# A change to a kernel

A Trainium2 kernel in raw Bass. Each change is traced through the code before it is run; then its result is given, and at the end why.

## The inputs

From the reference program:

~~~python
kernel_name = 'mk_gnn_preln_d4_gnn_r16_9cd523'
~~~

The reference program's inputs, by name, type and shape:

~~~text
x: float32 [625, 512]
src: int32 [20000]
dst: int32 [20000]
edge_weight: float32 [20000]
node_vec1: float32 [625, 1]
L0_gnn_W_conv: float32 [512, 128]
L0_gnn_b_conv: float32 [128]
L0_gnn_W_lin: float32 [128, 512]
L0_gnn_b_lin: float32 [512]
L1_gnn_W_l: float32 [512, 512]
L1_gnn_W_r: float32 [512, 512]
L1_gnn_b: float32 [512]
L2_gnn_f_w1: float32 [64, 16]
L2_gnn_f_b1: float32 [16]
L2_gnn_f_w2: float32 [16, 16]
L2_gnn_f_b2: float32 [16]
L2_gnn_s1_w: float32 [4, 16, 512]
L2_gnn_s1_b: float32 [4, 512]
L2_gnn_b1_w: float32 [4, 16, 512]
L2_gnn_b1_b: float32 [4, 512]
L2_gnn_wq: float32 [4, 512, 512]
L2_gnn_bq: float32 [4, 512]
L2_gnn_wk: float32 [4, 512, 512]
L2_gnn_bk: float32 [4, 512]
L2_gnn_wv: float32 [4, 512, 512]
L2_gnn_bv: float32 [4, 512]
L2_gnn_wo: float32 [4, 512, 512]
L2_gnn_bo: float32 [4, 512]
L2_gnn_s2_w: float32 [4, 16, 512]
L2_gnn_s2_b: float32 [4, 512]
L2_gnn_b2_w: float32 [4, 16, 512]
L2_gnn_b2_b: float32 [4, 512]
L2_gnn_m_w1: float32 [4, 512, 512]
L2_gnn_m_b1: float32 [4, 512]
L2_gnn_m_w2: float32 [4, 512, 512]
L2_gnn_m_b2: float32 [4, 512]
L3_gnn_W_f: float32 [512, 4, 64]
L3_gnn_att_src_f: float32 [4, 64]
L3_gnn_att_dst_f: float32 [4, 64]
L3_gnn_bias_f: float32 [256]
L3_gnn_W_b: float32 [512, 4, 64]
L3_gnn_att_src_b: float32 [4, 64]
L3_gnn_att_dst_b: float32 [4, 64]
L3_gnn_bias_b: float32 [256]
L3_gnn_W_fuse: float32 [512, 512]
L3_gnn_b_fuse: float32 [512]
L3_gnn_bn_gamma: float32 [512]
L3_gnn_bn_beta: float32 [512]
~~~

## The kernel

This version passes the check below. Parts that the changes do not touch are left out, as marked.

~~~python
from contextlib import ExitStack
import numpy as np
import concourse.bass as bass
from concourse import mybir
F32 = mybir.dt.float32
F32R = mybir.dt.float32r
BF16 = mybir.dt.bfloat16
F16 = mybir.dt.float16
I32 = mybir.dt.int32
ALU = mybir.AluOpType
ACT = mybir.ActivationFunctionType
AX = mybir.AxisListType
P = 128
N = 625
NT = (N + P - 1) // P
NP = NT * P
TAIL = N - (NT - 1) * P
HALF = NP // 2
D = 512
KT = D // P
# ... lines 21 to 27 left out
BLOCKS = 4
HEADS = 4
DH = D // HEADS
L3H = 4
L3C = D // (2 * L3H)
# ... lines 33 to 36 left out
NOEDGE = -1e30
RING = 6
STAGE = 2
LAG = 3
PRE_BIG = ["src", "w", "base", "dst", "vec", "z1", "cond"] + [f"l0_{t}" for t in range(NT)]
MID_BIG = ["agg"] + [f"l1_{t}" for t in range(NT)]
# ... lines 43 to 61 stand in the diff
L3_BIG = ([f"l3_{t}" for t in range(NT)] + [f"mt{t}" for t in range(NT)] + ["as"]
          + [f"am{j}" for j in range(NJ)] + ["vt"]
          + ["vb0"] + sum([[f"vb{j + 1}", f"va{j}"] if j < NJ - 1 else [f"va{j}"] for j in range(NJ)], [])
          + [f"x{k}" for k in range(KT)] + [f"f{o}" for o in range(KT)])
PRE_ROW = ["brow", "deg"] + [f"h{t}" for t in range(NT)] + [f"o{t}" for t in range(NT)]
MID_ROW = [f"z{t}" for t in range(NT)] + sum([[f"r{t}", f"a{t}"] for t in range(NT)], [])
BLOCK_ROW = [f"wo{t}" for t in range(NT)] + [f"m2_{t}" for t in range(NT)]
L3_ROW = [f"H{t}" for t in range(NT)] + [f"P{j}" for j in range(NJ)] + [f"y{t}" for t in range(NT)]
NBIG, NROW = 3, 2
BIG0 = {n: i for i, n in enumerate(PRE_BIG + MID_BIG)}
BIGB = len(BIG0)
BIGBLK = {n: BIGB + i for i, n in enumerate(BLOCK_BIG)}
BIG3 = {n: BIGB + BLOCKS * len(BLOCK_BIG) + i for i, n in enumerate(L3_BIG)}
ROW0 = {n: i for i, n in enumerate(PRE_ROW + MID_ROW)}
ROWB = len(ROW0)
ROWBLK = {n: ROWB + i for i, n in enumerate(BLOCK_ROW)}
ROW3 = {n: ROWB + BLOCKS * len(BLOCK_ROW) + i for i, n in enumerate(L3_ROW)}
assert len(BLOCK_BIG) % NBIG == 0 and len(BLOCK_ROW) % NROW == 0
Q_CONV, Q_LIN, Q_L, Q_R = 0, 1, 2, 2 + KT
RING_BLK = 2 + 2 * KT
PERBLK = 6 * KT
VECS = 3 * BLOCKS * KT + 4 * KT + 1
RING_L3 = RING_BLK + BLOCKS * PERBLK
S_COND = RING_BLK
S_BLK = S_COND + 4
S_PERBLK = PERBLK + 4
S_L3 = S_BLK + BLOCKS * S_PERBLK
assert PERBLK % RING == 0 and S_PERBLK % STAGE == 0
WQ, WK, WV, WO, W1, W2 = (KT * i for i in range(6))
LN_L1, LN_IN, LN_BLK = NT, 2 * NT, 3 * NT
LN_L3 = LN_BLK + NT + BLOCKS * 2 * NT
XN_L3 = LN_BLK + BLOCKS * 2 * NT
def wide(ap640):
    return ap640.rearrange("p (h n) -> p h n", h=2)
def build(nc, a, out):
    ctx = ExitStack()
    with ctx:
# ... lines 99 to 110 left out
        raw = sb("raw", [P, STAGE, D], F32)
        condw = sb("condw", [P, 4, D], F32R)
        condT = sb("condT", [P, NP], F32R)
        bias = sb("bias", [P, 3, D], F32)
# ... lines 115 to 151 left out
        bqk = cols[:, 0:3 * BLOCKS * KT].rearrange("p (i n) -> p i n", i=3)
# ... lines 153 to 156 left out
        yT = arena3[:, 0:2 * KT * NP].rearrange("p (s k n) -> p s k n", s=2, k=KT)
        pT = arena3[:, :].rearrange("p (s k n) -> p s k n", s=2, k=NT)
        qT = arena1[:, 0:2 * HEADS * NP].rearrange("p (s k n) -> p s k n", s=2, k=HEADS)
        kT = arena1[:, 2 * HEADS * NP:4 * HEADS * NP].rearrange("p (s k n) -> p s k n", s=2, k=HEADS)
# ... lines 161 to 172 left out
        rbuf = acc[:, 4 * NP:6 * NP].rearrange("p (b n) -> p b n", b=2)
# ... lines 174 to 190 left out
        def bwide(u):
            return big[u % NBIG][:, :, 0:HALF]
        def bflat(u):
            return big[u % NBIG][:, :, :].rearrange("p h n -> p (h n)")[:, 0:NP]
        def brow(u):
            return row[u % NROW][:, :]
        big_full = sem("big_full")
        big_read = sem("big_read")
        row_full = sem("row_full")
        row_read = sem("row_read")
        raw_ld = [sem(f"raw_ld{i}") for i in range(STAGE)]
        split_done = sem("split_done")
# ... lines 203 to 237 left out
        eps_up = sem("eps_up")
        rstd_up = sem("rstd_up")
        xn_up = sem("xn_up")
        z_up = sem("z_up")
        y1_up = sem("y1_up")
        yhi_up = sem("yhi_up")
# ... lines 244 to 246 left out
        xb_up = sem("xb_up")
# ... lines 248 to 263 left out
        hhi_up = sem("hhi_up")
        hlo_up = sem("hlo_up")
        shi_up = sem("shi_up")
        clo1_up = sem("clo1_up")
# ... lines 268 to 288 left out
        def ld_count(n):
            dmas = {S_COND + i: 5 for i in range(4)}
            for b in range(BLOCKS):
                dmas |= {S_BLK + b * S_PERBLK + PERBLK + i: 5 for i in range(4)}
            return sum(16 * dmas.get(i, 1) for i in range(n % STAGE, n + 1, STAGE))
        LD_PERBLK = ld_count(S_BLK + S_PERBLK) - ld_count(S_BLK)
        def ringpart(m):
            return ringw[:, m % RING, 0, :], ringw[:, m % RING, 1, :]
        def wait_apart(eng, semaphore, value):
            eng.wait_ge(semaphore, value)
            if not isinstance(value, int):
                eng.nop(nofuse=True)
        block = ctx.enter_context(nc.Block())
        def item_used(eng, n):
            j, st = divmod(n, NT)
            if st < NT - 1:
# ... lines 305 to 324 stand in the diff
                    g.wait_ge(e_up, j * (NT - 1) + st + 1)
                else:
                    g.wait_ge(big_read, BIG3[f"va{j}"] + 1)
                m = mask[:, st, :] if j < L3H else maskT[:, st, :]
                g.tensor_tensor(ebuf[n % 3], ebuf[n % 3], m, ALU.add).then_inc(em_up, 1)
            for o in range(KT):
                g.wait_ge(bn_up, 3 * o + 3)
# ... lines 332 to 348 stand in the diff
                act.wait_ge(em_up, n + 1)
                act.activation(ebuf[n % 3], ebuf[n % 3], ACT.Exp, bias=l3s[:, 4, st, j:j + 1]).then_inc(p_up, 1)
            for k in range(KT):
                act.wait_ge(big_full, BIG3[f"x{k}"] + 1)
                act.activation(combT[:, 0, k, :], bflat(BIG3[f"x{k}"]), ACT.Identity, bias=l3col[:, 0, k:k + 1]).then_inc(comb_hi_up, 1)
            for o in range(KT):
                act.wait_ge(sh_up, 3 * o + 3)
                act.activation(fT[:, o, :], fT[:, o, :], ACT.Relu, bias=bnc[:, 3, o:o + 1], scale=bnc[:, 2, o:o + 1]).then_inc(fn_up, 1)
        def pe_l3(pe, turn_norm):
# ... lines 358 to 360 left out
            for t in range(NT):
                u = BIG3[f"mt{t}"]
                free_big(pe, u)
                for st in range(NT):
                    ins = pe.transpose(bflat(u)[:, st * P:(st + 1) * P], mask[:, st, t * P:(t + 1) * P], ident[:, :])
                ins.then_inc(big_full, 1)
            pe.wait_ge(split_done, S_L3 + KT)
            for t in range(NT):
                u = ROW3[f"H{t}"]
# ... lines 370 to 376 left out
                ins.then_inc(row_full, 1)
# ... lines 378 to 400 left out
            for n in range(NJ * NT):
# ... lines 402 to 409 left out
                ins.then_inc(*((p_used, 1) if st < NT - 1 else (row_full, 1)))
# ... lines 411 to 414 left out
            for k in range(KT):
                u = BIG3[f"x{k}"]
                free_big(pe, u)
                pe.wait_ge(row_read, ROW3[f"P{NJ - 1}"] + 1)
# ... lines 419 to 421 left out
            for o in range(KT):
# ... lines 423 to 425 left out
                pe.wait_ge(split_done, S_L3 + KT + o + 1)
                wide_mm(pe, u, sum([parts(wcol(RING_L3 + KT + o, k), both(combT, k)) for k in range(KT)], [])).then_inc(big_full, 1)
            pe.wait_ge(fn_up, KT)
            for t in range(NT):
# ... lines 430 to 433 left out
                ins.then_inc(row_full, 1)
        def dve_l3(dve, tile_stats, relu_norm, step):
# ... lines 436 to 500 left out
            for n in range(NJ * NT):
# ... lines 502 to 510 left out
                ins = dve.scalar_tensor_tensor(wide(ebuf[n % 3]), bwide(u), l3s[:, 3, st, j:j + 1], wide(vbrow[j % 2]), ALU.add, ALU.max)
# ... lines 512 to 515 left out
            for k in range(KT):
                dve.wait_ge(comb_hi_up, k + 1)
                dve.scalar_tensor_tensor(combT[:, 1, k, :], bflat(BIG3[f"x{k}"]), l3col[:, 0, k:k + 1], f32(combT[:, 0, k, :]),
                                         ALU.add, ALU.subtract).then_inc(big_read, 1)
            for o in range(KT):
                u = BIG3[f"f{o}"]
                dve.wait_ge(big_full, u + 1)
                dve.tensor_scalar(wide(fT[:, o, :]), bwide(u), l3col[:, 1, o:o + 1], None, ALU.add).then_inc(big_read, 1)
# ... lines 524 to 534 left out
                dve.tensor_tensor(bnc[:, 3, o:o + 1], l3col[:, 3, o:o + 1], bnc[:, 3, o:o + 1], ALU.subtract).then_inc(sh_up, 1)
            for t in range(NT):
                u = ROW3[f"y{t}"]
                dve.wait_ge(row_full, u + 1)
                dve.tensor_tensor(x[:, t, :], x[:, t, :], brow(u), ALU.add).then_inc(row_read, 1)
        def finish(sp):
            for t in range(NT):
                sp.wait_ge(row_read, ROW3[f"y{t}"] + 1)
                rows = TAIL if t == NT - 1 else P
                sp.dma_start(out[t * P:t * P + rows, :], x[0:rows, t, :]).then_inc(stored, 16)
            sp.wait_ge(stored, 16 * NT)
        @block.sync
        def _(sp):
            sp.wait_ge(e_clear, 2)
            full = (NG - 1) * GROUP
            for i, lst in enumerate((a["src"], a["dst"], a["edge_weight"])):
                to = edge[:, i, :] if i == 2 else edge[:, i, :].bitcast(I32)
                sp.dma_start(to[0:NG - 1, :], lst[0:full].rearrange("(g e) -> g e", e=GROUP)).then_inc(e_ld, 16)
                sp.dma_start(to[NG - 1:NG, 0:ELAST], lst[full:E].rearrange("(o e) -> o e", o=1)).then_inc(e_ld, 16)
# ... lines 554 to 559 left out
            def stage(n, src, it=0):
                if n >= STAGE:
                    sp.wait_ge(split_done, n - STAGE + 1 + it * S_PERBLK)
                to = raw[:, n % STAGE, :]
                if len(src.shape) == 3:
                    to = to.rearrange("p (k c) -> p k c", k=src.shape[1])
                sp.dma_start(to, src).then_inc(raw_ld[n % STAGE], 16)
            def stage_cond(n, w, b, it=0):
                sp.wait_ge(split_done, n - STAGE + 1 + it * S_PERBLK)
                for i in range(4):
                    sp.dma_start(raw[32 * i:32 * i + C16, n % STAGE, :], w).then_inc(raw_ld[n % STAGE], 16)
                sp.dma_start(raw[C16:P:32, n % STAGE, :], b.unsqueeze(0).broadcast_to([4, D])).then_inc(raw_ld[n % STAGE], 16)
# ... lines 572 to 575 left out
            by_col = {WQ: a["L2_gnn_wq"], WK: a["L2_gnn_wk"], W1: a["L2_gnn_m_w1"]}
            by_row = {WV: a["L2_gnn_wv"], WO: a["L2_gnn_wo"], W2: a["L2_gnn_m_w2"]}
# ... lines 578 to 583 left out
            with sp.Fori(0, BLOCKS) as it:
                for i, (w, b) in enumerate(conds):
                    stage_cond(S_COND + i, w[it], b[it], it)
                for q in (WQ, WK, WV, WO, W1, W2):
                    for i in range(KT):
                        src = columns(by_col[q][it], i) if q in by_col else by_row[q][it][i * P:(i + 1) * P, :]
                        stage(S_BLK + q + i, src, it)
            for i, (w, b) in enumerate(conds):
                stage_cond(S_L3 - 4 + i, w[BLOCKS - 1], b[BLOCKS - 1])
            for i, w in enumerate((a["L3_gnn_W_f"], a["L3_gnn_W_b"])):
                for j in range(2):
                    stage(S_L3 + 2 * i + j, w[2 * j * P:2 * (j + 1) * P].rearrange("(k p) h c -> p k (h c)", p=P))
# ... lines 596 to 631 stand in the diff
                for k in range(HEADS * NT):
# ... lines 633 to 660 stand in the diff
            def step(ins):
                own[0] += 1
                ins.then_inc(gstep, 1)
                g.wait_ge(gstep, own[0])
            step(g.memset(ident[:, :], 0.0))
            g.affine_select(out=ident[:, :], in_=ident[:, :], compare_op=ALU.not_equal, fill=1.0, base=0,
                            pattern=[[-1, P]], channel_multiplier=1).then_inc(const0, 1)
            g.memset(ones[:, :], 1.0).then_inc(const0, 1)
            step(g.memset(half[:, :], -0.5))
            g.iota(iota16[:, :], [[1, NP]], base=0, channel_multiplier=0,
                   allow_small_or_imprecise_dtypes=True).then_inc(const0, 1)
            step(g.memset(fcol[:, :], 0.0))
# ... lines 673 to 678 left out
            step(g.memset(f_w2[:, :], 0.0))
            v0 = 0
            for b in ("bq", "bk", "m_b1"):
                g.dma_start(vec[v0:v0 + BLOCKS * KT, :], a["L2_gnn_" + b].rearrange("b (k p) -> (b k) p", p=P)).then_inc(vec_ld, 16)
# ... lines 683 to 699 left out
                g.affine_select(out=fcol[:, 2:3], in_=fcol[:, 2:3], compare_op=ALU.not_equal, fill=1.0,
                                base=-(32 * i + C16), pattern=[[0, 1]], channel_multiplier=1).then_inc(cb_one, 1)
            g.dma_start(bias[:, 0, :], a["L0_gnn_b_lin"].partition_broadcast(P)).then_inc(col_ld, 16)
            g.dma_start(bias[:, 1, :], a["L1_gnn_b"].partition_broadcast(P)).then_inc(col_ld, 16)
            def rstd_of(i, slot):
                wait_apart(g, aggr_up, i + 1)
# ... lines 706 to 722 stand in the diff
                    if lo == 32:
                        ins.then_inc(clo1_up, 1)
                        g.wait_ge(clo1_up, nth + 1 + it * 4)
                ins.then_inc(split_done, 1)
                g.wait_ge(split_done, n + 1 + it * S_PERBLK)
# ... lines 728 to 734 stand in the diff
                with g.Fori(0, NG // 2) as gi:
                    for b in range(2):
                        gr = gi * 2 + b
                        c = kp * NG + gr + 1
                        hot = hot_dst[:, b, :, 0:WIN]
                        g.wait_ge(hot_dst_up, c)
                        for i in range(3):
                            ins = g.tensor_tensor(
                                hot_dst[:, b, :, (i + 1) * WIN:(i + 2) * WIN], hot,
                                w_part[:, i, :, bass.ds(gr, 1)].broadcast_to([P, CH, WIN]), ALU.mult)
                        ins.then_inc(hot_w_up, 1)
            g.wait_ge(w_up, 3)
            g.tensor_tensor(degs[:, 2, :], degs[:, 1, :], half[:, :], ALU.pow).then_inc(dpow_up, 1)
            for t in range(NT):
                g.wait_ge(xn_up, t + 1)
                g.wait_ge(row_read, ROW0["brow"] + 1)
# ... lines 751 to 788 stand in the diff
                        act.activation(pT[:, 0, :, (k % NT) * P:(k % NT + 1) * P], bflat(u).rearrange("p (k n) -> p k n", k=NT),
                                       ACT.Copy).then_inc(phi_up, 1)
                    else:
# ... lines 792 to 803 stand in the diff
            act.activation(mask[0:C16, 2, :], mask[0:C16, 1, :], ACT.Sigmoid).then_inc(sig_done, 1)
            def turned_relu(u, i, t):
                act.wait_ge(big_full, u + 1)
                act.activation(yT[:, 0, :, t * P:(t + 1) * P], bflat(u)[:, 0:D].rearrange("p (k n) -> p k n", k=KT),
# ... lines 808 to 813 stand in the diff
            act.wait_ge(dinv_up, 1)
            for t in range(NT):
                act.wait_ge(row_full, ROW0[f"h{t}"] + 1)
# ... lines 817 to 824 stand in the diff
            act.activation(mask[:, :, :], mask[:, :, :], ACT.Ln).then_inc(ln_up, 1)
            for t in range(NT):
# ... lines 827 to 838 stand in the diff
                    ins = pe.matmul(big[u % NBIG][:, h, 0:HALF], l, r[:, h * HALF:(h + 1) * HALF],
                                    start=(i == 0), stop=(i == len(terms) - 1))
            return ins
        def row_mm(pe, to, terms):
            for i, (l, r) in enumerate(terms):
                ins = pe.matmul(to, l, r, start=(i == 0), stop=(i == len(terms) - 1))
# ... lines 845 to 847 left out
        def free_big(pe, u, it=0):
            if u >= NBIG:
                pe.wait_ge(big_read, u - NBIG + 1 + it)
        def free_row(pe, u, it=0):
            if u >= NROW:
                pe.wait_ge(row_read, u - NROW + 1 + it)
        def turn(pe, u, src, n):
            for k in range(n):
                ins = pe.transpose(bflat(u)[:, k * P:(k + 1) * P], src[:, k * P:(k + 1) * P], ident[:, :])
            return ins
        def wcol(m, k):
            return [w[:, k * P:(k + 1) * P] for w in ringpart(m)]
# ... lines 860 to 863 left out
        def pe_l2(pe):
            pe.wait_ge(condT_up, 2)
            with pe.Fori(0, BLOCKS) as it:
                nb, nr, ns = it * len(BLOCK_BIG), it * len(BLOCK_ROW), it * S_PERBLK
                def cond(ln, t):
                    u = BIGBLK[f"c{ln}_{t}"]
                    free_big(pe, u, nb)
                    if t == 0:
                        pe.wait_ge(split_done, S_COND + 2 * ln + 2 + ns)
# ... lines 873 to 875 left out
                def turn_y(ln, t):
                    u = BIGBLK[f"t{ln}_{t}"]
                    free_big(pe, u, nb)
                    pe.wait_ge(big_read, BIGBLK[f"c{ln}_{t}"] + nb + 1)
# ... lines 880 to 882 left out
                pe.wait_ge(big_read, BIGBLK["t0_4"] + nb + 1)
                for i in range(2):
                    for h in range(HEADS):
# ... lines 886 to 888 left out
                        pe.wait_ge(split_done, S_BLK + q + 1 + ns)
                        wide_mm(pe, u, sum([parts(wcol(RING_BLK + q, k), both(yT, k)) for k in range(KT)], [])).then_inc(big_full, 1)
                pe.wait_ge(split_done, S_BLK + WV + KT + ns)
                for t in range(NT):
                    u = BIGBLK[f"v{t}"]
                    free_big(pe, u, nb)
                    row_mm(pe, big[u % NBIG][:, 0, :], sum([parts(tile_of(yT, k, t), ringpart(RING_BLK + WV + k)) for k in range(KT)], [])).then_inc(big_full, 1)
                for what, k in ATT:
                    u = BIGBLK[f"{what}{k}"]
                    free_big(pe, u, nb)
                    if what == "S":
                        h, t = k // NT, k % NT
                        pe.wait_ge(big_read, BIGBLK[f"k{h}"] + nb + 1)
                        wide_mm(pe, u, parts(tile_of(qT, h, t), both(kT, h))).then_inc(big_full, 1)
                    elif what == "T":
                        pe.wait_ge(pn_up, it * HEADS * NT + k + 1)
                        turn(pe, u, pbuf[:, k % 4, :], NT).then_inc(big_full, 1)
                    else:
                        pe.wait_ge(big_read, BIGBLK[f"T{k * NT + NT - 1}"] + nb + 1)
                        pe.wait_ge(vlo_up, (it + 1) * NT)
                        wide_mm(pe, u, sum([parts([vrow[:, s, st, k * DH:(k + 1) * DH] for s in range(2)], both(pT, st))
                                            for st in range(NT)], [])).then_inc(big_full, 1)
                pe.wait_ge(big_read, BIGBLK["PV3"] + nb + 1)
                pe.wait_ge(split_done, S_BLK + WO + KT + ns)
                def out_row(t):
# ... lines 914 to 920 stand in the diff
                        rows += 1
                    (cond if n[0] == "c" else turn_y)(1, int(n[3]))
                pe.wait_ge(big_read, BIGBLK["t1_4"] + nb + 1)
                for o in range(KT):
                    u = BIGBLK[f"m{o}"]
                    free_big(pe, u, nb)
                    pe.wait_ge(split_done, S_BLK + W1 + o + 1 + ns)
                    wide_mm(pe, u, sum([parts(wcol(RING_BLK + W1 + o, k), both(yT, k)) for k in range(KT)], [])).then_inc(big_full, 1)
                pe.wait_ge(hlo_up, (it + 1) * KT)
                pe.wait_ge(split_done, S_BLK + W2 + KT + ns)
                for t in range(NT):
                    u = ROWBLK[f"m2_{t}"]
                    free_row(pe, u, nr)
                    row_mm(pe, brow(u)[:, :], sum([parts(tile_of(kT, k, t), ringpart(RING_BLK + W2 + k)) for k in range(KT)], [])).then_inc(row_full, 1)
        @block.tensor
        def _(pe):
# ... lines 937 to 954 left out
            pe.transpose(bflat(u)[:, 0:VECS], vec[:, :], ident[0:VECS, 0:VECS]).then_inc(big_full, 1)
# ... lines 956 to 966 left out
            def turn_norm(u, i, t):
                free_big(pe, u)
                pe.wait_ge(xn_up, i + 1)
# ... lines 970 to 975 left out
            with pe.Fori(0, passes + 1) as kp:
                with pe.Fori(0, NG // 2) as gi:
                    for b in range(2):
                        c = kp * NG + gi * 2 + b + 1
                        to = bflat(b)
# ... lines 981 to 994 left out
            pe.wait_ge(split_done, Q_LIN + 1)
            row_mm(pe, brow(ROW0["brow"])[:, :], parts([bc_hl[:, 0, :], bc_hl[:, 1, :]], ringpart(Q_LIN))).then_inc(row_full, 1)
            pe.wait_ge(diag_up, NT)
            to = brow(ROW0["deg"])
# ... lines 999 to 1003 left out
            ins.then_inc(row_full, 1)
            for t in range(NT):
                u = ROW0[f"h{t}"]
                free_row(pe, u)
                row_mm(pe, brow(u)[:, 0:P], sum([parts(tile_of(yT, k, t), wcol(Q_CONV, k)) for k in range(KT)], [])).then_inc(row_full, 1)
# ... lines 1009 to 1011 left out
            pe.wait_ge(row_read, ROW0["h4"] + 1)
            wide_mm(pe, u, sum([parts(both(h0, st), both(adj, st)) for st in range(NT)], [])).then_inc(big_full, 1)
# ... lines 1014 to 1021 left out
            for t in range(NT):
# ... lines 1023 to 1025 left out
                row_mm(pe, brow(u)[:, :], sum([parts(tile_of(yT, k, t), ringpart(Q_L + k)) for k in range(KT)], [])).then_inc(row_full, 1)
            pe.wait_ge(split_done, Q_R + KT)
            pe.wait_ge(clo_up, NT)
            for t in range(NT):
                u = ROW0[f"r{t}"]
                free_row(pe, u)
                row_mm(pe, brow(u)[:, :], sum([parts(tile_of(yT, k, t), ringpart(Q_R + k)) for k in range(KT)], [])).then_inc(row_full, 1)
                u = ROW0[f"a{t}"]
                pe.wait_ge(row_read, ROW0["z4"] + 1)
                free_row(pe, u)
                row_mm(pe, brow(u)[:, :], sum([parts(tile_of(adj, st, t), both(vrow, st)) for st in range(NT)], [])).then_inc(row_full, 1)
            pe_l2(pe)
            pe_l3(pe, turn_norm)
        def dve_l2(dve, tile_stats, normalise, f32):
            for t in range(NT):
# ... lines 1041 to 1043 left out
                dve.wait_ge(xn_up, LN_IN + t + 1)
# ... lines 1045 to 1047 left out
            with dve.Fori(0, BLOCKS) as it:
                nb, nr = it * len(BLOCK_BIG), it * len(BLOCK_ROW)
                def scaled(ln, t):
# ... lines 1051 to 1053 left out
                    dve.wait_ge(big_full, u + nb + 1)
                    dve.wait_ge(xn_up, i + 1)
                    if t >= 2:
                        dve.wait_ge(big_full, BIGBLK[f"t{ln}_{t - 2}"] + nb + 1)
                    dve.scalar_tensor_tensor(ybuf[:, t % 2, :], big[u % NBIG][:, 0, :], 1.0, xn[:, t % 2, :],
                                             ALU.add, ALU.mult).then_inc(y1_up, 1)
                    dve.wait_ge(y1_up, it * 2 * NT + ln * NT + t + 1)
                    dve.tensor_tensor(ybuf[:, t % 2, :], big[u % NBIG][:, 1, :], ybuf[:, t % 2, :], ALU.add).then_inc(big_read, 1)
                def turned_rest(ln, t):
                    u = BIGBLK[f"t{ln}_{t}"]
                    dve.wait_ge(yhi_up, 2 * NT + it * 2 * NT + ln * NT + t + 1)
                    dve.tensor_tensor(yT[:, 1, :, t * P:(t + 1) * P], bflat(u)[:, 0:D].rearrange("p (k n) -> p k n", k=KT),
                                      f32(yT[:, 0, :, t * P:(t + 1) * P]), ALU.subtract).then_inc(big_read, 1)
                def residual(name, t, xb, i, slot):
                    u = ROWBLK[f"{name}{t}"]
                    dve.wait_ge(row_full, u + nr + 1)
                    dve.wait_ge(xb_up, xb)
                    dve.tensor_tensor(z[:, t, :], brow(u)[:, :], z[:, t, :], ALU.add).then_inc(row_read, 1)
                    dve.wait_ge(row_read, u + nr + 1)
# ... lines 1073 to 1075 left out
                for i, to in enumerate((qT, kT)):
                    for h in range(HEADS):
                        u = BIGBLK["qk"[i] + str(h)]
                        dve.wait_ge(qkhi_up, it * 2 * HEADS + i * HEADS + h + 1)
                        dve.scalar_tensor_tensor(wide(to[:, 1, h, :]), bwide(u), bqk[:, i, bass.ds(it * KT + h, 1)],
                                                 wide(f32(to[:, 0, h, :])), ALU.add, ALU.subtract).then_inc(big_read, 1)
                for t in range(NT):
                    u = BIGBLK[f"v{t}"]
                    dve.wait_ge(bias_ld, 48 * it + 48)
                    dve.wait_ge(big_full, u + nb + 1)
                    if t >= 2:
                        dve.wait_ge(vlo_up, it * NT + t - 1)
                    dve.tensor_tensor(vbuf[:, t % 2, :], big[u % NBIG][:, 0, :], bias[:, 0, :], ALU.add).then_inc(big_read, 1)
                heads = it * HEADS * NT
                for what, k in ATT + [("last", 0)]:
                    if what == "S":
                        u = BIGBLK[f"S{k}"]
                        t = k % NT
                        if k >= 4:
                            dve.wait_ge(big_full, BIGBLK[f"T{k - 4}"] + nb + 1)
                        wait_apart(dve, big_full, u + nb + 1)
                        dve.tensor_tensor_reduce(wide(pbuf[:, k % 4, :]), bwide(u), wide(mask[:, t, :]), 1.0, -3e38,
                                                 ALU.add, ALU.max, smax[:, k:k + 1]).then_inc(big_read, 1)
                        dve.wait_ge(big_read, u + nb + 1)
                        dve.tensor_scalar(nsmax[:, k:k + 1], smax[:, k:k + 1], -DH ** -0.5, None, ALU.mult).then_inc(nb_up, 1)
                    if what == "S" and k >= 1 or (what, k) == ("T", HEADS * NT - LAG):
                        j = k - 1 if what == "S" else HEADS * NT - 1
                        dve.wait_ge(exp_up, heads + j + 1)
                        dve.reciprocal(rden[:, j:j + 1], den[:, j:j + 1]).then_inc(rden_up, 1)
                    if what == "T":
                        u, t = BIGBLK[f"T{k}"], k % NT
                        dve.wait_ge(phi_up, heads + k + 1)
                        dve.tensor_tensor(pT[:, 1, :, t * P:(t + 1) * P], bflat(u).rearrange("p (k n) -> p k n", k=NT),
                                          f32(pT[:, 0, :, t * P:(t + 1) * P]), ALU.subtract).then_inc(big_read, 1)
                    elif what == "PV":
                        u = BIGBLK[f"PV{k}"]
                        dve.wait_ge(ohi_up, it * HEADS + k + 1)
                        dve.tensor_tensor(wide(qT[:, 1, k, :]), bwide(u), wide(f32(qT[:, 0, k, :])), ALU.subtract).then_inc(big_read, 1)
                xb = NT + it * 2 * NT + 1
                done = 0
                for n in norm_order(1):
                    while done < NT and n[0] == "c" and done < int(n[3]) + 2:
# ... lines 1118 to 1130 stand in the diff
                dve.tensor_tensor(x[:, t, :], x[:, t, :], z[:, t, :], ALU.add).then_inc(x_up, 1)
        @block.vector
        def _(dve):
            own = [0]
            def step(ins):
                own[0] += 1
                ins.then_inc(dstep, 1)
                dve.wait_ge(dstep, own[0])
            def f32(ap):
                return ap.bitcast(F32)
# ... lines 1141 to 1146 left out
            step(dve.tensor_copy(edge[0:NG, 3, :], edge[0:NG, 0, :].bitcast(I32)))
            step(dve.tensor_copy(edge[0:NG, 4, :], edge[0:NG, 1, :].bitcast(I32)))
            step(dve.tensor_reduce(mnmx[0:NG, 0:1], edge[0:NG, 4, :], AX.X, ALU.min))
            step(dve.tensor_reduce(mnmx[0:NG, 1:2], edge[0:NG, 4, :], AX.X, ALU.max))
            step(dve.tensor_tensor(mnmx[0:NG, 2:3], mnmx[0:NG, 1:2], mnmx[0:NG, 0:1], ALU.subtract))
# ... lines 1152 to 1154 left out
            for name, to in (("src", src_col), ("w", w_col)):
                dve.wait_ge(big_full, BIG0[name] + 1)
                dve.tensor_copy(to[:, :, :], bflat(BIG0[name])[:, 0:CH * NG].rearrange("p (j g) -> p j g", j=CH)).then_inc(big_read, 1)
# ... lines 1158 to 1160 left out
            dve.tensor_reduce(span[:, 0:1], bflat(u)[:, NG:2 * NG], AX.X, ALU.max).then_inc(big_read, 1)
            u = BIG0["dst"]
            dve.wait_ge(big_full, u + 1)
            dve.tensor_tensor(dst_rel[:, :, :], bflat(u)[:, 0:CH * NG].rearrange("p (j g) -> p j g", j=CH),
                              base_f[:, :].unsqueeze(1).broadcast_to([P, CH, NG]), ALU.subtract).then_inc(big_read, 1)
# ... lines 1166 to 1178 left out
            dve.tensor_copy(cols[:, :], bflat(u)[:, 0:VECS]).then_inc(big_read, 1)
# ... lines 1180 to 1197 left out
            dve.tensor_scalar(wide(z1), big[u % NBIG][0:C16, :, 0:HALF], fcol[0:C16, 3:4], None, ALU.add).then_inc(big_read, 1)
# ... lines 1199 to 1204 left out
            dve.tensor_scalar(wide(ct), bwide(u), fcol[:, 2:3], None, ALU.add).then_inc(big_read, 1)
# ... lines 1206 to 1208 left out
            dve.tensor_tensor(condT[64:P, :], ct[64:P], f32(condT[64:P, :]), ALU.subtract).then_inc(condT_up, 1)
# ... lines 1210 to 1213 left out
            def normalise(i, ixn, slot, src, t):
                dve.wait_ge(rstd_up, i + 1)
                dve.tensor_scalar(xn[:, t % 2, :], src, mv[:, slot, 0:1], rstd[:, slot:slot + 1],
                                  ALU.subtract, ALU.mult).then_inc(xn_up, 1)
            def turned_rest(u, i, t):
                dve.wait_ge(yhi_up, i + 1)
                dve.scalar_tensor_tensor(yT[:, 1, :, t * P:(t + 1) * P], bflat(u)[:, 0:D].rearrange("p (k n) -> p k n", k=KT),
                                         0.0, f32(yT[:, 0, :, t * P:(t + 1) * P]), ALU.max, ALU.subtract).then_inc(big_read, 1)
# ... lines 1222 to 1364 left out
~~~

## The check

Each version is built for the chip and then run in the instruction-level simulator with its race detector on. The run must end, and the outputs must be finite and agree with the reference within bounds. A version can fail by a data race, a semaphore race, a deadlock, NaN or inf, wrong values, a read of memory that it has not written, or a refusal by the build. The simulator fills memory that was never written with NaN and refuses most reads of bytes that still belong to an earlier tile. The race detector takes semaphore waits and drains, with what follows from them, as order. Queue order serves between TensorE's matmuls and transposes, except in the row-tile case below; on another engine it does not order a compute instruction's write after an earlier compute instruction's read, whatever the distance. It also counts as data races, when nothing orders them, two engines on one PSUM bank and 32-partition quadrant, reads included; two matmuls from different row tiles of one tiling mode into one bank and quadrant; and two Pool instructions in which different Q7 cores both read or both write the same 16 partitions, the cores being counted from each operand's start partition. A wait on an engine's compute instruction covers its earlier compute instructions. Most reads of SBUF or PSUM bytes last written under another tensor's name are refused, padding included.

## Change 1, to the kernel above

~~~diff
--- before.py
+++ after.py
@@ -43,19 +43,18 @@
 def norm_order(ln):
     return [f"c{ln}_0", f"c{ln}_1", f"t{ln}_0", f"c{ln}_2", f"t{ln}_1", f"c{ln}_3", f"t{ln}_2",
             f"c{ln}_4", f"t{ln}_3", f"t{ln}_4"]
-def attention_order():
+def attention_order(scores_first):
     steps = []
     for k in range(HEADS * NT + LAG):
-        if k < HEADS * NT:
-            steps.append(("S", k))
+        scores = [("S", k)] if k < HEADS * NT else []
         kk = k - LAG
-        if kk >= NT and kk % NT == 0:
-            steps.append(("PV", kk // NT - 1))
-        if kk >= 0:
-            steps.append(("T", kk))
-    steps.append(("PV", HEADS - 1))
-    return steps
-ATT = attention_order()
+        turned = [("PV", kk // NT - 1)] if kk >= NT and kk % NT == 0 else []
+        turned += [("T", kk)] if kk >= 0 else []
+        steps += scores + turned if scores_first else turned + scores
+    return steps + [("PV", HEADS - 1)]
+ATT = attention_order(True)
+ATT_ACT = attention_order(False)
+IN_HEADS = (4, 6, 8, 10)
 BLOCK_BIG = (norm_order(0) + [f"q{h}" for h in range(HEADS)] + [f"k{h}" for h in range(HEADS)]
              + [f"v{t}" for t in range(NT)] + [f"{a}{b}" for a, b in ATT] + norm_order(1)
              + [f"m{o}" for o in range(KT)])
@@ -305,20 +304,17 @@
                 eng.wait_ge(p_used, j * (NT - 1) + st + 1)
             else:
                 eng.wait_ge(row_full, ROW3[f"P{j}"] + 1)
-        def pool_l3(g, rstd_of, split):
+        def pool_l3(g, rstd_of, rest):
             def item(i):
-                split(S_L3 + i, ringpart(RING_L3 + i))
-            g.wait_ge(row_full, ROWB + BLOCKS * len(BLOCK_ROW))
+                rest(S_L3 + i, ringpart(RING_L3 + i))
             item(2)
             for t in range(NT):
                 rstd_of(LN_L3 + t, t)
             item(3)
+            g.wait_ge(row_full, ROWB + BLOCKS * len(BLOCK_ROW))
             g.memset(Hx[:, :, :, L3C:L3C + 1], 1.0).then_inc(one_up, 1)
-            item(KT)
-            item(KT + 1)
-            g.wait_ge(row_full, ROW3["H4"] + 1)
-            item(KT + 2)
-            item(KT + 3)
+            for i in range(KT):
+                item(KT + i)
             for n in range(NJ * NT):
                 j, st = divmod(n, NT)
                 if st < NT - 1:
@@ -332,17 +328,23 @@
                 g.tensor_scalar(bnc[:, 0, o:o + 1], mv3[:, o, 1:2], EPS, 1.0, ALU.add, ALU.mult).then_inc(bn_eps_up, 1)
                 g.wait_ge(bn_eps_up, o + 1)
                 g.tensor_tensor(bnc[:, 1, o:o + 1], bnc[:, 0, o:o + 1], half[:, 0:1], ALU.pow).then_inc(bn_rstd_up, 1)
-        def act_l3(act, turned_relu):
+        def act_l3(act, high, turned_relu):
+            def item(i):
+                high(S_L3 + i, ringpart(RING_L3 + i)[0])
             act.wait_ge(row_read, ROWB + BLOCKS * len(BLOCK_ROW))
             for i, n in enumerate(("L3_gnn_att_src_", "L3_gnn_att_dst_")):
                 for d in range(2):
                     act.dma_start(bias[:, i, d * L3H * L3C:(d + 1) * L3H * L3C],
                                   a[n + "fb"[d]].rearrange("h c -> (h c)").partition_broadcast(P)).then_inc(bias_ld, 16)
             for t in range(NT):
+                if t < 4:
+                    item(2 + t)
                 turned_relu(BIG3[f"l3_{t}"], 0, t)
             for t in range(NT):
                 act.wait_ge(row_full, ROW3[f"H{t}"] + 1)
                 act.activation(Hx[:, t, :, 0:L3C], brow(ROW3[f"H{t}"]).rearrange("p (j c) -> p j c", j=NJ), ACT.Copy).then_inc(hx_up, 1)
+            item(6)
+            item(7)
             act.wait_ge(as_up, 2)
             for n in range(NJ * NT):
                 j, st = divmod(n, NT)
@@ -596,36 +598,30 @@
             for i in range(KT):
                 stage(S_L3 + KT + i, columns(a["L3_gnn_W_fuse"], i))
             finish(sp)
-        def pool_l2(g, rstd_of, split, split_cond):
+        def pool_l2(g, rstd_of, rest, rest_cond):
             for i in range(4):
-                split_cond(S_COND + i, i, i)
-            for t in range(NT):
-                rstd_of(LN_IN + t, t)
+                rest_cond(S_COND + i, i, i, behind=LN_IN + i - 1 if i else None)
+                rstd_of(LN_IN + i, i)
+            rstd_of(LN_IN + NT - 1, NT - 1)
             for i in range(2):
-                g.wait_ge(row_full, ROW0["z4"] + 1)
-                split(S_BLK + i, ringpart(RING_BLK + i))
+                rest(S_BLK + i, ringpart(RING_BLK + i))
             for t in range(NT):
                 rstd_of(LN_BLK + t, NT + t)
             with g.Fori(0, BLOCKS) as it:
-                nb, nr = it * len(BLOCK_BIG), it * len(BLOCK_ROW)
-                def quarters(q, first, last, used, v):
-                    g.wait_ge(used, v)
+                def rests(q, first, last):
                     for i in range(first, last):
-                        split(S_BLK + q + i, ringpart(RING_BLK + q + i), it)
-                quarters(WQ, 2, KT, row_full, ROWB + nr)
-                quarters(WK, 0, 2, row_full, ROWB + nr)
+                        rest(S_BLK + q + i, ringpart(RING_BLK + q + i), it)
+                def add_bias(ln, t, b):
+                    g.wait_ge(xn_up, LN_BLK + it * 2 * NT + ln * NT + t + 1)
+                    g.tensor_tensor(z[:, t, :], z[:, t, :], bias[:, b, :], ALU.add).then_inc(xb_up, 1)
+                rests(WQ, 2, KT)
+                rests(WK, 0, 2)
                 g.wait_ge(bias_ld, 48 * it + 48)
                 for t in range(NT):
-                    g.wait_ge(xn_up, LN_BLK + it * 2 * NT + t + 1)
-                    g.tensor_tensor(z[:, t, :], z[:, t, :], bias[:, 1, :], ALU.add).then_inc(xb_up, 1)
-                quarters(WK, 2, 3, big_full, BIGBLK["q0"] + nb + 1)
-                quarters(WK, 3, 4, big_full, BIGBLK["q1"] + nb + 1)
-                quarters(WV, 0, 1, big_full, BIGBLK["q2"] + nb + 1)
-                quarters(WV, 1, 2, big_full, BIGBLK["q3"] + nb + 1)
-                quarters(WV, 2, 3, big_full, BIGBLK["k0"] + nb + 1)
-                quarters(WV, 3, 4, big_full, BIGBLK["k1"] + nb + 1)
-                quarters(WO, 0, 1, big_full, BIGBLK["k2"] + nb + 1)
-                quarters(WO, 1, 2, big_full, BIGBLK["k3"] + nb + 1)
+                    add_bias(0, t, 1)
+                rests(WK, 2, KT)
+                rests(WV, 0, KT)
+                rests(WO, 0, 2)
                 for t in range(NT):
                     g.wait_ge(vhi_up, it * NT + t + 1)
                     g.tensor_tensor(vrow[:, 1, t, :], vbuf[:, t % 2, :], vrow[:, 0, t, :].bitcast(F32), ALU.subtract).then_inc(vlo_up, 1)
@@ -633,28 +629,25 @@
                     wait_apart(g, rden_up, it * HEADS * NT + k + 1)
                     g.tensor_scalar(pbuf[:, k % 4, :], pbuf[:, k % 4, :], rden[:, k:k + 1], flag[:, 1, k % NT:k % NT + 1],
                                     ALU.mult, ALU.mult).then_inc(pn_up, 1)
-                    if k in (4, 6, 8, 10):
-                        i = (k - 4) // 2
-                        quarters(WO if i < 2 else W1, (i + 2) % KT, (i + 2) % KT + 1, big_full, BIGBLK["v4"] + nb + 1)
+                    if k in IN_HEADS:
+                        i = IN_HEADS.index(k)
+                        rests(WO if i < 2 else W1, (i + 2) % KT, (i + 2) % KT + 1)
                 for t in range(NT):
                     rstd_of(LN_BLK + it * 2 * NT + NT + t, t)
-                quarters(W1, 2, 4, row_full, ROWBLK["wo4"] + nr + 1)
+                rests(W1, 2, KT)
                 for t in range(NT):
-                    g.wait_ge(xn_up, LN_BLK + it * 2 * NT + NT + t + 1)
-                    g.tensor_tensor(z[:, t, :], z[:, t, :], bias[:, 2, :], ALU.add).then_inc(xb_up, 1)
-                quarters(W2, 0, 2, row_full, ROWBLK["wo4"] + nr + 1)
-                for o in range(KT):
-                    g.wait_ge(hhi_up, it * KT + o + 1)
-                    g.tensor_tensor(kT[:, 1, o, :], rbuf[:, o % 2, :], kT[:, 0, o, :].bitcast(F32), ALU.subtract).then_inc(hlo_up, 1)
-                    if o < 2:
-                        quarters(W2, 2 + o, 3 + o, big_full, BIGBLK[f"m{o}"] + nb + 1)
+                    add_bias(1, t, 2)
+                    if t in (1, 2):
+                        rests(W2, t - 1, t)
+                rests(W2, 2, KT)
                 for i in range(4):
-                    split_cond(S_BLK + PERBLK + i, i, 4 + i, it)
-                    rstd_of(LN_BLK + (it + 1) * 2 * NT + i, NT + i)
+                    tile = LN_BLK + (it + 1) * 2 * NT + i
+                    rest_cond(S_BLK + PERBLK + i, i, 4 + i, it, behind=tile - 2 if i >= 2 else None)
+                    if i >= 1:
+                        rstd_of(tile - 1, NT + i - 1)
                 for i in range(2):
-                    g.wait_ge(big_full, BIGBLK["m3"] + nb + 1)
-                    split(S_BLK + S_PERBLK + i, ringpart(RING_BLK + i), it)
-                rstd_of(LN_BLK + (it + 1) * 2 * NT + NT - 1, 2 * NT - 1)
+                    rest(S_BLK + S_PERBLK + i, ringpart(RING_BLK + i), it)
+                    rstd_of(LN_BLK + (it + 1) * 2 * NT + 3 + i, NT + 3 + i)
         @block.gpsimd
         def _(g):
             own = [0]
@@ -706,17 +699,16 @@
                 g.tensor_scalar(veps[:, slot:slot + 1], mv[:, slot, 1:2], EPS, 1.0, ALU.add, ALU.mult).then_inc(eps_up, 1)
                 g.wait_ge(eps_up, i + 1)
                 g.tensor_tensor(rstd[:, slot:slot + 1], veps[:, slot:slot + 1], half[:, 0:1], ALU.pow).then_inc(rstd_up, 1)
-            def split(n, to, it=0):
-                r = raw[:, n % STAGE, :]
-                wait_apart(g, raw_ld[n % STAGE], ld_count(n) + it * LD_PERBLK)
-                g.tensor_copy(to[0], r).then_inc(shi_up, 1)
+            def rest(n, to, it=0):
                 g.wait_ge(shi_up, n + 1 + it * S_PERBLK)
-                g.tensor_tensor(to[1], r, to[0].bitcast(F32), ALU.subtract).then_inc(split_done, 1)
-            def split_cond(n, kind, nth, it=0):
+                g.tensor_tensor(to[1], raw[:, n % STAGE, :], to[0].bitcast(F32), ALU.subtract).then_inc(split_done, 1)
+            def rest_cond(n, kind, nth, it=0, behind=None):
+                if behind is None:
+                    g.wait_ge(split_done, n + it * S_PERBLK)
+                else:
+                    g.wait_ge(rstd_up, behind + 1)
                 r = raw[:, n % STAGE, :]
                 to = condw[:, kind, :]
-                wait_apart(g, raw_ld[n % STAGE], ld_count(n) + it * LD_PERBLK)
-                g.tensor_copy(to, r).then_inc(shi_up, 1)
                 g.wait_ge(shi_up, n + 1 + it * S_PERBLK)
                 for lo in (32, 96):
                     ins = g.tensor_tensor(to[lo:lo + 32, :], r[lo:lo + 32, :], to[lo:lo + 32, :].bitcast(F32), ALU.subtract)
@@ -728,7 +720,7 @@
             for t in range(NT):
                 rstd_of(t, t)
             for m in range(RING):
-                split(m, ringpart(m))
+                rest(m, ringpart(m))
             g.wait_ge(w_ready, 2)
             passes = g.value_load(span_i[0:1, 1:2], min_val=0, max_val=NP // WIN)
             with g.Fori(0, passes + 1) as kp:
@@ -751,38 +743,47 @@
                 g.tensor_tensor(x[:, t, :], x[:, t, :], bias[:, 0, :], ALU.add).then_inc(xb_up, 1)
             for t in range(NT):
                 rstd_of(LN_L1 + t, NT + t)
-            for m, used, v in ((6, row_full, ROW0["h4"]), (7, row_full, ROW0["o4"]), (8, row_full, ROW0["z4"]), (9, row_full, ROW0["z4"])):
-                g.wait_ge(used, v + 1)
-                split(m, ringpart(m))
-            pool_l2(g, rstd_of, split, split_cond)
-            pool_l3(g, rstd_of, split)
-        def act_l2(act):
+            for m in range(RING, RING_BLK):
+                rest(m, ringpart(m))
+            pool_l2(g, rstd_of, rest, rest_cond)
+            pool_l3(g, rstd_of, rest)
+        def act_l2(act, high):
             with act.Fori(0, BLOCKS) as it:
                 nb, nr = it * len(BLOCK_BIG), it * len(BLOCK_ROW)
+                def highs(q, first, last):
+                    for i in range(first, last):
+                        high(S_BLK + q + i, ringpart(RING_BLK + q + i)[0], it)
+                def turned(ln, t):
+                    u = BIGBLK[f"t{ln}_{t}"]
+                    act.wait_ge(big_full, u + nb + 1)
+                    act.activation(yT[:, 0, :, t * P:(t + 1) * P], bflat(u)[:, 0:D].rearrange("p (k n) -> p k n", k=KT),
+                                   ACT.Copy).then_inc(yhi_up, 1)
                 act.wait_ge(row_read, ROWB + nr)
                 for i, b in enumerate(("bv", "bo", "m_b2")):
                     act.dma_start(bias[:, i, :], a["L2_gnn_" + b][it].partition_broadcast(P)).then_inc(bias_ld, 16)
-                def turned(ln):
-                    for t in range(NT):
-                        u = BIGBLK[f"t{ln}_{t}"]
-                        act.wait_ge(big_full, u + nb + 1)
-                        act.activation(yT[:, 0, :, t * P:(t + 1) * P], bflat(u)[:, 0:D].rearrange("p (k n) -> p k n", k=KT),
-                                       ACT.Copy).then_inc(yhi_up, 1)
-                turned(0)
+                for t in range(NT):
+                    if t < 4:
+                        highs((WQ, WK)[t // 2], (t + 2) % KT, (t + 2) % KT + 1)
+                    turned(0, t)
                 for i, to in enumerate((qT, kT)):
                     for h in range(HEADS):
                         u = BIGBLK["qk"[i] + str(h)]
                         act.wait_ge(big_full, u + nb + 1)
                         act.activation(wide(to[:, 0, h, :]), bwide(u), ACT.Identity,
                                        bias=bqk[:, i, bass.ds(it * KT + h, 1)]).then_inc(qkhi_up, 1)
+                        n = i * HEADS + h + 2
+                        highs((WK, WV, WO)[n // KT], n % KT, n % KT + 1)
                 for t in range(NT):
                     act.wait_ge(big_read, BIGBLK[f"v{t}"] + nb + 1)
                     act.activation(vrow[:, 0, t, :], vbuf[:, t % 2, :], ACT.Copy).then_inc(vhi_up, 1)
-                for what, k in ATT:
+                for what, k in ATT_ACT:
                     if what == "S":
                         act.wait_ge(nb_up, it * HEADS * NT + k + 1)
                         act.activation(pbuf[:, k % 4, :], pbuf[:, k % 4, :], ACT.Exp, bias=nsmax[:, k:k + 1],
                                        scale=DH ** -0.5, accum_out=den[:, k:k + 1]).then_inc(exp_up, 1)
+                        if k in IN_HEADS:
+                            i = IN_HEADS.index(k)
+                            highs(WO if i < 2 else W1, (i + 2) % KT, (i + 2) % KT + 1)
                     elif what == "T":
                         u = BIGBLK[f"T{k}"]
                         act.wait_ge(big_full, u + nb + 1)
@@ -792,12 +793,28 @@
                         u = BIGBLK[f"PV{k}"]
                         act.wait_ge(big_full, u + nb + 1)
                         act.activation(wide(qT[:, 0, k, :]), bwide(u), ACT.Copy).then_inc(ohi_up, 1)
-                turned(1)
+                for t in range(NT):
+                    turned(1, t)
+                    if t == 2:
+                        act.wait_ge(row_full, ROWBLK["wo4"] + nr + 1)
+                    if t >= 2:
+                        highs((W1, W1, W2)[t - 2], (2, 3, 0)[t - 2], (3, 4, 1)[t - 2])
+                highs(W2, 1, 2)
                 for o in range(KT):
                     act.wait_ge(big_read, BIGBLK[f"m{o}"] + nb + 1)
                     act.activation(kT[:, 0, o, :], rbuf[:, o % 2, :], ACT.Copy).then_inc(hhi_up, 1)
+                    if o < 2:
+                        highs(W2, 2 + o, 3 + o)
+                    else:
+                        for i in (2 * o - 4, 2 * o - 3):
+                            high(S_BLK + PERBLK + i, condw[:, i, :], it)
+                for i in range(2):
+                    high(S_BLK + S_PERBLK + i, ringpart(RING_BLK + i)[0], it)
         @block.scalar
         def _(act):
+            def high(n, to, it=0):
+                act.wait_ge(raw_ld[n % STAGE], ld_count(n) + it * LD_PERBLK)
+                act.activation(to, raw[:, n % STAGE, :], ACT.Copy).then_inc(shi_up, 1)
             act.wait_ge(emb_up, 1)
             act.activation(tmp64[4], tmp64[3], ACT.Sin).then_inc(sin_done, 1)
             act.wait_ge(big_read, BIG0["z1"] + 1)
@@ -808,6 +825,8 @@
                                ACT.Relu).then_inc(yhi_up, 1)
             for t in range(NT):
                 turned_relu(BIG0[f"l0_{t}"], t, t)
+            for m in range(RING):
+                high(m, ringpart(m)[0])
             act.wait_ge(diag_up, NT)
             for t in range(NT):
                 act.activation(adj[:, 0, t, :], w_acc[:, t, :], ACT.Copy).then_inc(whi_up, 1)
@@ -817,8 +836,11 @@
                 act.activation(h0[:, 0, t, :], brow(ROW0[f"h{t}"])[:, 0:P], ACT.Copy, scale=degs[:, 3, t:t + 1]).then_inc(h0hi_up, 1)
             act.wait_ge(big_full, BIG0["agg"] + 1)
             act.activation(wide(aT[:, 0, :]), bwide(BIG0["agg"]), ACT.Copy).then_inc(ahi_up, 1)
+            high(RING, ringpart(RING)[0])
             for t in range(NT):
                 act.activation(adj[:, 0, t, :], cnt_acc[:, t, :], ACT.Copy).then_inc(chi_up, 1)
+            act.wait_ge(row_full, ROW0["o4"] + 1)
+            high(RING + 1, ringpart(RING + 1)[0])
             for t in range(NT):
                 turned_relu(BIG0[f"l1_{t}"], NT + t, t)
             act.wait_ge(clamp_up, 1)
@@ -827,12 +849,19 @@
                 act.wait_ge(row_full, ROW0[f"z{t}"] + 1)
                 act.activation(vrow[:, 0, t, :], brow(ROW0[f"z{t}"]), ACT.Copy).then_inc(zhi_up, 1)
             for t in range(NT):
+                if t == 0:
+                    for m in range(RING + 2, RING_BLK):
+                        high(m, ringpart(m)[0])
+                else:
+                    high(S_COND + t - 1, condw[:, t - 1, :])
                 act.wait_ge(row_read, ROW0[f"a{t}"] + 1)
                 if t >= 2:
                     act.wait_ge(l1p_up, t - 1)
                 act.activation(sg[:, t % 2, :], t2[:, t % 2, :], ACT.Sigmoid).then_inc(gate_up, 1)
-            act_l2(act)
-            act_l3(act, turned_relu)
+            for i in range(2):
+                high(S_BLK + i, ringpart(RING_BLK + i)[0])
+            act_l2(act, high)
+            act_l3(act, high, turned_relu)
         def wide_mm(pe, u, terms):
             for i, (l, r) in enumerate(terms):
                 for h in range(2):
@@ -914,7 +943,8 @@
                     u = ROWBLK[f"wo{t}"]
                     free_row(pe, u, nr)
                     row_mm(pe, brow(u)[:, :], sum([parts(tile_of(qT, h, t), ringpart(RING_BLK + WO + h)) for h in range(HEADS)], [])).then_inc(row_full, 1)
-                rows = 0
+                out_row(0)
+                rows = 1
                 for n in norm_order(1):
                     if rows < NT and n[0] == "c":
                         out_row(rows)
@@ -1118,13 +1148,17 @@
                         residual("wo", done, xb + done, LN_BLK + it * 2 * NT + NT + done, done)
                         done += 1
                     (scaled if n[0] == "c" else turned_rest)(1, int(n[3]))
-                for o in range(KT):
-                    u = BIGBLK[f"m{o}"]
-                    dve.wait_ge(big_full, u + nb + 1)
-                    if o >= 2:
-                        dve.wait_ge(hlo_up, it * KT + o - 1)
-                    dve.tensor_scalar(wide(rbuf[:, o % 2, :]), bwide(u), bqk[:, 2, bass.ds(it * KT + o, 1)], 0.0,
-                                      ALU.add, ALU.max).then_inc(big_read, 1)
+                for o in range(KT + 1):
+                    if o < KT:
+                        u = BIGBLK[f"m{o}"]
+                        dve.wait_ge(big_full, u + nb + 1)
+                        if o >= 2:
+                            dve.wait_ge(hlo_up, it * KT + o - 1)
+                        dve.tensor_scalar(wide(rbuf[:, o % 2, :]), bwide(u), bqk[:, 2, bass.ds(it * KT + o, 1)], 0.0,
+                                          ALU.add, ALU.max).then_inc(big_read, 1)
+                    if o >= 1:
+                        dve.wait_ge(hhi_up, it * KT + o)
+                        dve.tensor_tensor(kT[:, 1, o - 1, :], rbuf[:, (o - 1) % 2, :], f32(kT[:, 0, o - 1, :]), ALU.subtract).then_inc(hlo_up, 1)
                 for t in range(NT):
                     residual("m2_", t, xb + NT + t, LN_BLK + (it + 1) * 2 * NT + t, NT + t)
             for t in range(NT):
~~~

### Trace

1. Diff, in order.
 - `attention_order` gains a flag. `ATT` keeps scores first; `ATT_ACT` puts PV/T before S.
 - `pool_l3`: `split` becomes `rest`, the row_full wait moves down to the Hx memset, and the H4 wait goes.
 - `act_l3`: `high` for items 2 to 7.
 - `pool_l2`: the `quarters` waits go; cond rests and rstd are interleaved through `behind`; the hlo subtraction leaves Pool.
 - `rest`/`rest_cond`: Pool no longer copies the high part nor waits raw_ld.
 - `act_l2`: highs between activations, `ATT_ACT`.
 - Scalar block: `high` defined and used for items 0 to 13 and the first two WQ.
 - PE: `out_row(0)` is hoisted.
 - DVE: computes kT low from rbuf, incrementing hlo_up.

2. Handshake. ACT: `act.wait_ge(raw_ld...)`, Copy, `.then_inc(shi_up, 1)`. Pool: `g.wait_ge(shi_up, n + 1 + it * S_PERBLK)`, subtract, split_done. SP refills after split_done n-1, which covers both readers of raw for n-2. shi_up now has only ACT as its incrementer, in item order 0, 1, 2, and so on. raw_ld holds one item at a time per slot: the next load follows split_done, which follows shi_up, which follows the wait. The ordering of raw is complete.

3. Do the ring slots lose their protection with the `quarters` waits? Slot is m % 6. Items 0-5 are first uses. Item 6 (slot 0) replaces Q_CONV; ACT has waited row_full h0..h4. Item 7 waits o4. Items 8, 9 replace Q_L entries after z4. WQ0, WQ1 (m=10, 11, slots 4, 5) replace Q_L items 4, 5, also after z4. In the block, WQ2, WQ3, WK0, WK1 use slots 0-3 after `act.wait_ge(row_read, ROWB + nr)`, covering the r rows in trip 0 and m2 rows in trips 1-3. Protected.

4. In the q/k loop, n = i*4+h+2. At q0, n=2 is WK2, slot 4, replacing WQ0. q3 gives n=5, WV1 replacing WQ3. k0 gives WV2 replacing WK0, and k3 gives n=9, WO1 replacing WK3. Each follows the big_full wait for the head that read the old item. WO2, WO3, W1_0, W1_1 at k=4, 6, 8, 10 replace WV0-3, after ACT waited big_read v4. W1_2, W1_3, W2_0, W2_1 replace WO0-3 behind the wo4 wait. W2_2 and W2_3 follow m0 and m1. Next WQ0, WQ1 replace W1_2, W1_3 after m3. Pool's low-half write follows shi_up and inherits each order.

5. L3: RING_L3 = 106, slot 4. Items 2-5 take slots 0-3 after all rows are read. Items 6, 7 take slots 4, 5 after H4. The memset of Hx still follows the full row_full wait. Closed.

6. condw: ACT overwrites kinds 0, 1 at o=2 and 2, 3 at o=3, after big_read of m2/m3. PE issued those matmuls after c1_4, and the Trainium skill (the TensorE page) states that matmuls complete in program order. No reader is left.

7. Q7 core mapping: does `rest_cond` at start partition 32 meet an unordered earlier Pool access? Item S_COND waits split_done 10, the last rest. i=1..3 wait rstd_up for LN_IN+i-1, the preceding Pool instruction. In the block, i=0 waits split_done S_BLK+PERBLK, i=1 the previous cond, i=2 `behind` = base+0 (issued at i=1), i=3 base+1 (issued at i=2). After the cond, `g.wait_ge(split_done, n + 1 ...)` orders the next instruction. The Trainium skill (GPSIMD) says consecutive Pool instructions are no barrier between cores; these waits supply it. rstd slots run 5, 6, 7, 8, 9 as earlier.

8. Can the new coupling deadlock? Block start: high WK0 needs rest WQ2, which Pool does before its biases. WV0 needs rest WK2, after add_bias(0, 4), which needs xn_up of tile 4; ACT has finished turned(0, t) by then. At the end: Pool's rest W2_0 sits after add_bias(1, 1) and waits for ACT past turned(1, 4). That needs DVE's normalisation of tile 4, whose rstd Pool finished earlier; biases of tiles 2-4 feed only m2 residuals. No cycle.

9. MLP tail: high cond 0, 1 need rests W2_2, W2_3, available without rstd. hhi for o=3 then follows. cond 2, 3 need rest_cond 0, 1, both before the first rstd. Next WQ0 needs rest_cond 2, after rstd base+0, after the m2_0 residual; PE has hlo and W2 by then. It drains.

10. Attention: at step 3 ACT waits T0 before exp 3. T0 needs pn 0, rden 0, exp 0. T0's slot needs S1 read. At step 8, ACT takes PV0 and T5 before exp 8; DVE needs only exp 7 for rden 7 there. PE's S8 needs T3 read, T5 needs T4 read; both precede. At the end exp 19 precedes T17, where DVE wants exp 19. pbuf slots still wait for T(k-4). W1_0 at k=8 needs rest WO2 after pn 4, i.e. rden 4 at DVE's S5. Good.

11. DVE kT low: o=0 writes rbuf 0; o=1 writes rbuf 1, waits hhi 1, subtracts, hlo=1. o=2 waits hlo >= 1, which is its own completed subtraction, and ACT's read is covered by hhi 1. o=3 waits 2. o=4 only subtracts, hlo=4, which PE awaits. The rbuf read follows its own write through big_read, ACT, hhi. Old kT readers on PE are behind m0. Both SBUF inputs start at partition 0.

12. PE: row0, row1, c0, row2, c1, row3 and so on. DVE takes residuals 0 and 1 before c0, so row2's free_row (wo0 read) is met. Five rows in all: rows is 5 at c1_3.

13. Before the block: high(13) sits ahead of gate 4. Its load needs rest_cond(11), which follows rstd_of(LN_IN+0). That requires DVE to publish tile 0's LN_IN statistics before gate 4. The DVE lines are left out. ACT's `l1p_up` wait shows DVE works per tile, and nothing printed makes statistics wait for all gates. Item 5 of L3 likewise needs the tile 4 statistics before turned_relu 3; those lines are left out as well.

14. Operands: ACT Copy from SBUF F32 into F32R mirrors the existing kT writes from rbuf, and condw bytes are covered over all partitions. Raw padding rows in cond stages hold earlier weights, thus finite. Register-valued waits ahead of activations already occur (nb_up).

15. Forecast: a pass. The riskiest new access is ACT's overwrite of live ring slots, closed by the per-head big_full waits and the row_full wo4 wait. The remaining doubt is the unseen DVE tile order of step 13.

Verdict before the run: it passes the check (chance of passing: 82 in 100).

### Result

The version passed the check.

## Why change 1 passed

A near version failed with a data race:

~~~text
RaceCondition: Serialization hazard (Pool instruction with Q7 core 2 reading SBUF partitions 32-47 then Pool instruction with Q7 core 0 reading SBUF partitions 32-47): the earlier instruction is Pool instruction #201 and engine Pool is only synchronized with Pool instructions through #200 when the current instruction issues; two Q7 cores both reading, or both writing, the same 16 SBUF partitions at the same time can corrupt data and hang the Pool engine (seen on trn2 hardware). Make the Pool engine wait for the earlier instruction's completion before it issues the current one.
Earlier instruction:
[cut]
~~~

From that version to this one (the hunks that bear on the fault; one other is left out):

~~~diff
--- before.py
+++ after.py
@@ -606,5 +601,5 @@
         def pool_l2(g, rstd_of, rest, rest_cond):
             for i in range(4):
-                rest_cond(S_COND + i, i, i)
+                rest_cond(S_COND + i, i, i, behind=LN_IN + i - 1 if i else None)
                 rstd_of(LN_IN + i, i)
             rstd_of(LN_IN + NT - 1, NT - 1)
@@ -647,7 +642,8 @@
                 rests(W2, 2, KT)
                 for i in range(4):
-                    rest_cond(S_BLK + PERBLK + i, i, 4 + i, it)
+                    tile = LN_BLK + (it + 1) * 2 * NT + i
+                    rest_cond(S_BLK + PERBLK + i, i, 4 + i, it, behind=tile - 2 if i >= 2 else None)
                     if i >= 1:
-                        rstd_of(LN_BLK + (it + 1) * 2 * NT + i - 1, NT + i - 1)
+                        rstd_of(tile - 1, NT + i - 1)
                 for i in range(2):
                     rest(S_BLK + S_PERBLK + i, ringpart(RING_BLK + i), it)
@@ -707,5 +703,9 @@
                 g.wait_ge(shi_up, n + 1 + it * S_PERBLK)
                 g.tensor_tensor(to[1], raw[:, n % STAGE, :], to[0].bitcast(F32), ALU.subtract).then_inc(split_done, 1)
-            def rest_cond(n, kind, nth, it=0):
+            def rest_cond(n, kind, nth, it=0, behind=None):
+                if behind is None:
+                    g.wait_ge(split_done, n + it * S_PERBLK)
+                else:
+                    g.wait_ge(rstd_up, behind + 1)
                 r = raw[:, n % STAGE, :]
                 to = condw[:, kind, :]
~~~

The easiest place to break is `rest_cond`. Its subtractions start at partitions 32 and 96, while `rest` and `rstd_of` use operands starting at 0. In a start-0 instruction Q7 core 2 reads partitions 32-47; in the one with `lo` = 32, core 0 reads them. The rule, given by the message and the check, makes that a data race unless Pool waits for the earlier instruction.

Before the change Pool itself ran `g.tensor_copy(to, r).then_inc(shi_up, 1)` and then waited on `shi_up`, so the wait ordered Pool behind its own work. Now ACT raises `shi_up`, so that wait alone need not order Pool behind its latest instruction. The near version had only that wait, and its message reports exactly cores 2 and 0 on 32-47, with Pool synchronized through #200 and not #201. Likely #201 is a `rest` subtraction or the last `pow` of `rstd_of`; the earlier instruction is cut.

This version adds `g.wait_ge(split_done, n + it * S_PERBLK)` or `g.wait_ge(rstd_up, behind + 1)`. The values name the preceding Pool instruction: `split_done` 10 before S_COND, LN_IN+i-1 for i = 1 to 3, and inside the block the last W2 rest, the previous cond, then tiles base+0 and base+1. The exit is ordered by `g.wait_ge(split_done, n + 1 + it * S_PERBLK)`. A chip run is not run.

The trace in hindsight. The forecast was right. Step 7 decided it: it named the start-partition hazard, recounted all eight entries into `rest_cond` correctly and found the ordering wait for each, which the near version's message confirms as the real risk. Step 13 rested on left-out DVE lines: high(13) before gate 4 needs `rest_cond` of item 11, behind `rstd_of(LN_IN+0)`, and L3 item 5 needs tile 4's statistics before `turned_relu` 3. The pass settles in the simulator that neither chain deadlocks. Step 15 ranked the ring-slot overwrite as riskiest; those waits do hold, but the near failure lay at the accesses of step 7.

To carry over. When a Pool operation moves to another engine, check whether Pool's wait on its semaphore also ordered Pool against itself, above all before an instruction whose operands start at a different partition.
